# A change to a kernel

A Trainium2 kernel in raw Bass. Each change is traced through the code before it is run; then its result is given, and at the end why.

## The inputs

From the reference program:

~~~python
kernel_name = 'mk_conv_preact_d2_conv_nchw256_r4_df77d2'
~~~

The reference program's inputs, by name, type and shape:

~~~text
x: float32 [8, 64, 16, 16]
L0_conv_in_proj_w: float32 [324, 64]
L0_conv_conv_w: float32 [128, 4]
L0_conv_conv_b: float32 [128]
L0_conv_dt_bias: float32 [4]
L0_conv_A_log: float32 [4]
L0_conv_D: float32 [4]
L0_conv_norm_w: float32 [64]
L0_conv_out_proj_w: float32 [64, 128]
L0_conv_se_w1: float32 [16, 64]
L0_conv_se_b1: float32 [16]
L0_conv_se_w2: float32 [64, 16]
L0_conv_se_b2: float32 [64]
L1_conv_bn1_g: float32 [64]
L1_conv_bn1_b: float32 [64]
L1_conv_bn1_m: float32 [64]
L1_conv_bn1_v: float32 [64]
L1_conv_conv1_w: float32 [64, 64, 3, 3]
L1_conv_bn2_g: float32 [64]
L1_conv_bn2_b: float32 [64]
L1_conv_bn2_m: float32 [64]
L1_conv_bn2_v: float32 [64]
L1_conv_conv2_w: float32 [64, 64, 3, 3]
L1_conv_threshold: float32 [1]
~~~

## The kernel

This version passes the check below. Parts that the changes do not touch are left out, as marked.

~~~python
from contextlib import ExitStack
import numpy as np
import concourse.bass as bass
from concourse import mybir
ALU = mybir.AluOpType
ACT = mybir.ActivationFunctionType
AX = mybir.AxisListType
F32 = mybir.dt.float32
BF16 = mybir.dt.bfloat16
P = 128
BATCH, CH, SIDE = 8, 64, 16
TOK = SIDE * SIDE
HALF_B = BATCH // 2
COLS = HALF_B * TOK
BANK = 512
HEADS, HDIM, NST, TAPS = 4, 16, 32, 4
CHUNK = 64
TILES = BATCH * TOK // P
IH = TILES * HEADS
PSIDE = SIDE + 2
W33 = 9 * CH
PARTS = 3
GRP = 16
GROUPS = IH // GRP
SELK = 2 * PARTS * GRP
EPS = 1e-5
MAGIC = 1.5 * 2.0 ** 23
LEVELS = 255.0
_z = (1 + np.cos(np.pi * (np.arange(64) + 0.5) / 64)) / 18
_s = np.sqrt(_z)
SERIES = [float(c) for c in np.polyfit(_z, np.arctanh(_s) / _s, 6)]
V_CWX, V_CBX = 0, 4
V_CWB, V_CBB = 5, 9
V_CWC, V_CBC = 10, 14
V_D, V_NW = 15, 16
# ... lines 36 to 38 left out
V_TH = 27
V_DTB, V_ALOG = 28, 32
V_PAIR = 36
V_N = 36 + P
K_ID, K_HALF, K_ROW, K_ES, K_EM, K_DELTA, K_SEL = 0, 128, 256, 320, 448, 480, 544
K_N = 576
A_XS, A_B, A_C, A_DT, A_Z = 0, 128, 384, 640, 648
A_N = 776
B_Z0, B_X0, B_O1, B_O2, B_F1, B_F2 = 0, 128, 256, 384, 512, 544
B_N = 672
def build(nc, x, wa, wb, vec, cst, c1n, c1t, c2t, out):
    with ExitStack() as ctx:
        def sb(name, shape, dt=F32):
            return ctx.enter_context(nc.sbuf_tensor(name, shape, dt))
        def sem(name):
            return ctx.enter_context(nc.semaphore(name))
# ... lines 55 to 57 left out
        vc = sb("vc", [P, V_N])
# ... lines 59 to 75 left out
        xc = sb("xc", [P, HALF_B, TOK])
# ... lines 77 to 81 left out
        xtap1 = sb("xtap1", [P, TAPS - 1, 2, TOK])
# ... lines 83 to 113 left out
        sg0 = sb("sg0", [P, COLS])
        g0 = sb("g0", [P, COLS])
        yp = sb("yp", [P, TILES, CH])
        y1 = sb("y1", [P, COLS])
        yg = sb("yg", [P, COLS])
        ysq = sb("ysq", [P, COLS])
        ms = sb("ms", [P, TILES])
        sd = sb("sd", [P, TILES])
# ... lines 122 to 127 left out
        s4 = sb("s4", [P, HALF_B])
        ones = sb("ones", [P, 1])
        f1 = sb("f1", [32, HALF_B])
        sg = sb("sg", [P, HALF_B])
        x1 = sb("x1", [P, HALF_B, TOK])
        res = sb("res", [P, HALF_B, TOK])
        onep = sb("onep", [P, HALF_B])
        a4 = sb("a4", [P, HALF_B])
        b4 = sb("b4", [P, HALF_B])
        qab = sb("qab", [P, 2 * COLS])
        qa, qb = (qab[:, COLS * i:COLS * i + COLS].rearrange("p (b t) -> p b t", t=TOK) for i in range(2))
        xtap = (qab[:, 0:6 * TOK].rearrange("p (k b t) -> p k b t", k=TAPS - 1, t=TOK), xtap1)
        qc = sb("qc", [P, HALF_B, TOK])
        x0_sb = qc[:, :, :].rearrange("p b t -> p (b t)")
        h1 = sb("h1", [P, HALF_B, PSIDE, PSIDE], BF16)
        h2 = sb("h2", [P, HALF_B, PSIDE, PSIDE], BF16)
        o_sb = sb("o_sb", [P, HALF_B, TOK])
        preload = sb("preload", [P, 1])
        wk1 = sb("wk1", [P, 9, 2, CH], BF16)
        wk2 = sb("wk2", [P, 9, 2, CH], BF16)
        wst = sb("wst", [P, 4, 6])
        wmv = sb("wmv", [P, 2, 2])
# ... lines 150 to 153 left out
        ps = ctx.enter_context(nc.psum_tensor("ps", [P, 8, BANK], F32))
        XS, BB, CB, DTB, ZB, STAT, WARM = (0, 1), 2, 3, 4, (5, 6), 7, 6
        SPREAD, XTB = (2, 3), (0, 1)
        GB, BTB = (5, 6), 7
        Z0B, X0B = (5, 7), (6, 4)
        SB, YA, YI, OUT_T, SSQ, PO = (2, 3), (0, 1), (5, 6), (5, 6), (2, 3), (4, 7)
        SE, C1, C2 = (0, 1), (2, 3), (5, 6, 2)
        ld_x0, ld_x1, ld_wa, ld_vec, ld_cst, ld_wb = (sem(n) for n in ("ld_x0", "ld_x1", "ld_wa", "ld_vec", "ld_cst", "ld_wb"))
        ld_w1n, ld_w1t, ld_w2t = (sem(n) for n in ("ld_w1n", "ld_w1t", "ld_w2t"))
        st_out = sem("st_out")
        dve_step, pool_step = sem("dve_step"), sem("pool_step")
        zero_bf, zero_dam, zero_m_dve, zero_mm, zero_xdz, zero_h, zero_c, zero_conv, zero_wk = (
            sem(n) for n in ("zero_bf", "zero_dam", "zero_m_dve", "zero_mm", "zero_xdz", "zero_h", "zero_c", "zero_conv", "zero_wk"))
        sel_ready, delta_ready = sem("sel_ready"), sem("delta_ready")
        mv_ready, msq_ready, gm_ready, var_ready, rstd_ready, nbias_ready, u_dve, u_act = (
            sem(n) for n in ("mv_ready", "msq_ready", "gm_ready", "var_ready", "rstd_ready", "nbias_ready", "u_dve", "u_act"))
        xs_proj, b_proj, c_proj, dt_proj, z_proj, z0_proj, x0_proj = (
            sem(n) for n in ("xs_proj", "b_proj", "c_proj", "dt_proj", "z_proj", "z0_proj", "x0_proj"))
        x_tap, x_first_tap, x_conv1, b_tap, c_tap, x_conv, b_conv, c_conv, x_silu, b_silu, c_silu = (
            sem(n) for n in ("x_tap", "x_first_tap", "x_conv1", "b_tap", "c_tap", "x_conv", "b_conv", "c_conv", "x_silu", "b_silu", "c_silu"))
        a_ready, dt_arg, dt_neg, dt_exp, dt_ready, da_ready, parts_ready = (
            sem(n) for n in ("a_ready", "dt_arg", "dt_neg", "dt_exp", "dt_ready", "da_ready", "parts_ready"))
        row_ready, rows_sb, prow_ready, emr_ready, pt_ready, pt_sb = (
            sem(n) for n in ("row_ready", "rows_sb", "prow_ready", "emr_ready", "pt_ready", "pt_sb"))
        spread, scanned, le_ready = sem("spread"), sem("scanned"), sem("le_ready")
        silu_z, z0_silu, gate_sb, gated0 = sem("silu_z"), sem("z0_silu"), sem("gate_sb"), sem("gated0")
        g_ready, g_sb, m_dve, m_pool = sem("g_ready"), sem("g_sb"), sem("m_dve"), sem("m_pool")
        xt_ready, bt_ready, bt_sb, xd_ready, x2_ready = (
            sem(n) for n in ("xt_ready", "bt_ready", "bt_sb", "xd_ready", "x2_ready"))
        s_ready, h_ready, hb_dve, hb_act, yi_ready, yp_ready, ya_ready = (
            sem(n) for n in ("s_ready", "h_ready", "hb_dve", "hb_act", "yi_ready", "yp_ready", "ya_ready"))
        yg_ready, ysq_ready, out_t, ssq_ready, ms_ready, sd_ready, on_ready, o_ready = (
            sem(n) for n in ("yg_ready", "ysq_ready", "out_t", "ssq_ready", "ms_ready", "sd_ready", "on_ready", "o_ready"))
        g0_sum, osum_ready = sem("g0_sum"), sem("osum_ready")
        s4_ready, f1_ready, f1_sb, f2_ready, sg_ready, x1_ready = (
            sem(n) for n in ("s4_ready", "f1_ready", "f1_sb", "f2_ready", "sg_ready", "x1_ready"))
        relu1, h1_ready, conv1, relu2, h2_ready, conv2, o_done = (
            sem(n) for n in ("relu1", "h1_ready", "conv1", "relu2", "h2_ready", "conv2", "o_done"))
        a4_ready, aw_ready, w_mm, w_dve, w_act = (sem(n) for n in ("a4_ready", "aw_ready", "w_mm", "w_dve", "w_act"))
        std_ready, w_norm, w_int, wq_ready, bn_ready, norm_w_ready = (
            sem(n) for n in ("std_ready", "w_norm", "w_int", "wq_ready", "bn_ready", "norm_w_ready"))
        block = ctx.enter_context(nc.Block())
        tiles = [(j, b, k) for j in range(2) for b in range(2) for k in range(2)]
        def tile(j, b, k, h=0):
            return 8 * j + 4 * b + 2 * k + h
        def wide(ap, n):
            return ap.unsqueeze(2).broadcast_to([ap.shape[0], ap.shape[1], n])
        @block.sync
        def _(sp):
            sp.dma_start(x_sb[:, 0:2, :], x[:, 0:2, :]).then_inc(ld_x0, 16)
            sp.dma_start(vc[:, :], vec).then_inc(ld_vec, 16)
            sp.dma_start(wa_sb[:, :], wa).then_inc(ld_wa, 16)
            sp.dma_start(w2t[:, :], c2t).then_inc(ld_w2t, 16)
            sp.dma_start(w1t[:, :], c1t).then_inc(ld_w1t, 16)
            for m, bs in enumerate((slice(0, 2), slice(2, 3), slice(3, 4))):
                sp.wait_ge(o_done, m + 1)
                sp.dma_start(out[:, bs, :], o_sb[:, bs, :]).then_inc(st_out, 16)
            sp.wait_ge(st_out, 48)
        @block.tensor
        def _(pe):
            mul = nc.tensor.matmul
            def pair_stats(bank, col, turn):
                o = ps[:, bank, col:col + 2 * HALF_B].rearrange("p (b e) -> p b e", e=2)
                pe.wait_ge(mv_ready, turn)
                mul(o, pair, mv[:, :, :], start=True, stop=False)
                pe.wait_ge(msq_ready, turn)
                mul(o[:, :, 1], pair, msq[:, :], start=False, stop=True).then_inc(gm_ready, 1)
            def keep_warm(count, bank=WARM):
                for _ in range(count):
                    mul(ps[:, bank, :], zbf[:, 0:P], zbf[:, :], start=True, stop=True)
# ... lines 224 to 245 left out
            for m in range(2):
                mul(ps[:, XS[m], :], wa_sb[:, A_XS:A_XS + P], u[:, 2 * m:2 * m + 2, :], start=True, stop=True).then_inc(xs_proj, 1)
            pe.wait_ge(w_dve, 1)
            mul(ps[0:CH, STAT, 80:81], one_row, mxr[:, :], start=True, stop=True)
# ... lines 250 to 271 left out
            def spread_rows(g):
                if g >= 2:
                    pe.wait_ge(scanned, g - 1)
                j, i4 = divmod(g, 4)
                o = ps[:, SPREAD[g % 2], :].rearrange("p (b h t) -> p b h t", b=2, t=CHUNK)
                for head in range(HEADS):
                    last = mul(o[:, :, head, :], sel[:, HEADS * i4 + head, :], rows3[:, 2 * j:2 * j + 2, :], start=True, stop=True)
                last.then_inc(spread, 1)
            def inner_products(b, c):
                k, c2 = divmod(c, 2)
                return mul(ps[64 * c2:64 * c2 + 64, GB[b], 256 * k:256 * k + 256], bc[:, b, CHUNK * c:CHUNK * c + CHUNK],
                           cblk[:, b, c, :, :], start=True, stop=True)
            def x_to_tokens(j):
                pe.wait_ge(x_silu, 2 - j)
                for b in range(2):
                    for k in range(2):
                        col = P * (2 * b + k)
                        last = nc.tensor.transpose(ps[:, XTB[j], col:col + P], xc[:, 2 * j + b, P * k:P * k + P], ident)
                last.then_inc(xt_ready, 1)
            pe.wait_ge(rows_sb, 1)
            pe.wait_ge(b_tap, 4)
            spread_rows(0)
            def gate_z(m):
                mul(ps[:, Z0B[m], :], wb_sb[:, B_Z0:B_Z0 + P], u[:, 2 * m:2 * m + 2, :], start=True, stop=True).then_inc(z0_proj, 1)
            def gate_x(m):
                mul(ps[:, X0B[m], :], wb_sb[:, B_X0:B_X0 + P], u[:, 2 * m:2 * m + 2, :], start=True, stop=True).then_inc(x0_proj, 1)
            pe.wait_ge(ld_wb, 16)
            pe.wait_ge(silu_z, 1)
            gate_z(0)
            pe.wait_ge(c_conv, 1)
            spread_rows(1)
            pe.wait_ge(prow_ready, 1)
# ... lines 304 to 315 left out
            pe.wait_ge(z0_silu, 1)
            pe.wait_ge(c_silu, 4)
            pe.wait_ge(b_silu, 1)
            def inner_pair(part):
                b, c = divmod(2 * part, 4)
                inner_products(b, c)
                inner_products(b, c + 1).then_inc(g_ready, 1)
# ... lines 323 to 351 left out
            gate_x(1)
            def inside(j, b):
                for k in range(2):
                    for e in range(2):
                        for h in range(2):
                            for pr in range(2):
                                q0 = 64 * h + 32 * pr
                                i, head = tile(j, b, k, h), 2 * pr + e
                                col = P * (2 * b + k)
                                mul(ps[q0:q0 + 32, YA[j], col:col + P], xdz[:, i, head, :, :], mm[:, i, head, :, :],
                                    start=(b, k, e) == (0, 0, 0), stop=False)
            pe.wait_ge(xd_ready, 4)
            pe.wait_ge(m_dve, 1)
            pe.wait_ge(m_pool, 1)
            inside(0, 0)
            pe.wait_ge(m_dve, 2)
            pe.wait_ge(m_pool, 2)
            inside(0, 1)
            pe.wait_ge(gate_sb, 1)
            pe.wait_ge(hb_dve, 2)
            pe.wait_ge(hb_act, 2)
            pe.wait_ge(c_silu, 5)
            for j in range(2):
                for b in range(2):
                    for c in range(4):
                        k, c2 = divmod(c, 2)
                        col = P * (2 * b + k)
                        o = ps[64 * c2:64 * c2 + 64, YI[j], col:col + P]
                        if c == 0:
                            last = mul(o, zbf[:, 0:CHUNK], zbf[:, 0:P], start=True, stop=True)
                        else:
                            last = mul(o, csilu[:, b, CHUNK * c:CHUNK * c + CHUNK], hblk[:, c - 1, b, j, :, :], start=True, stop=True)
                last.then_inc(yi_ready, 1)
            def from_states(j):
                pe.wait_ge(yp_ready, j + 1)
                for b in range(2):
                    for k in range(2):
                        col = P * (2 * b + k)
                        i = tile(j, b, k)
                        last = mul(ps[:, YA[j], col:col + P], yp[:, i:i + 2, :].rearrange("p h e -> p (h e)"), ident,
                                   start=False, stop=(b, k) == (1, 1))
                last.then_inc(ya_ready, 1)
            pe.wait_ge(m_dve, 3)
            pe.wait_ge(m_pool, 3)
            inside(1, 0)
            from_states(0)
            pe.wait_ge(m_dve, 4)
            pe.wait_ge(m_pool, 4)
            inside(1, 1)
            pe.wait_ge(h_ready, 1)
            from_states(1)
            pe.wait_ge(gated0, 2)
            for m in range(2):
                mul(ps[:, PO[m], :], wb_sb[:, B_O1:B_O1 + P], g0[:, BANK * m:BANK * m + BANK], start=True, stop=False)
            pe.wait_ge(norm_w_ready, 1)
            pe.wait_ge(h_ready, 1)
            for j in range(2):
                pe.wait_ge(yp_ready, 2)
                pe.wait_ge(ysq_ready, j + 1)
                for t in range(4):
                    at = slice(BANK * j + P * t, BANK * j + P * t + P)
                    last = mul(ps[:, SSQ[j], P * t:P * t + P], ysq[:, at], half_ones, start=True, stop=True)
                last.then_inc(ssq_ready, 1)
                for t in range(4):
                    at = slice(BANK * j + P * t, BANK * j + P * t + P)
                    last = mul(ps[:, OUT_T[j], P * t:P * t + P], yg[:, at], wo2[:, :], start=True, stop=True)
                last.then_inc(out_t, 1)
            def out_sums(j):
                mul(ps[:, SE[j], 16:18], wb_sb[:, B_O1:B_O1 + P], g0s[:, 2 * j:2 * j + 2], start=True, stop=False)
                for b in range(2):
                    for k in range(2):
                        i = tile(j, b, k)
                        last = mul(ps[:, SE[j], 16 + b:17 + b], on[:, i:i + 2, :].rearrange("p h e -> p (h e)"), ones[:, :],
                                   start=False, stop=(b, k) == (1, 1))
                last.then_inc(osum_ready, 1)
            def back(j, t):
                i = 8 * j + 2 * t
                return mul(ps[:, PO[j], P * t:P * t + P], on[:, i:i + 2, :].rearrange("p h e -> p (h e)"), ident,
                           start=False, stop=(t == 3))
# ... lines 431 to 450 left out
            keep_warm(15)
            def conv(o, wk, src, bs):
                for tap in range(9):
                    dy, dx = divmod(tap, 3)
                    last = mul(o, wk[:, tap, :, :], src[:, bs, dy:dy + SIDE, dx:dx + SIDE], start=(tap == 0), stop=(tap == 8))
                return last
            pe.wait_ge(wq_ready, 2)
            for m in range(2):
                pe.wait_ge(h1_ready, m + 1)
                conv(ps[:, C1[m], :], wk1, h1, slice(2 * m, 2 * m + 2)).then_inc(conv1, 1)
            pe.wait_ge(wq_ready, 4)
            pe.wait_ge(h2_ready, 1)
            conv(ps[:, C2[0], :], wk2, h2, slice(0, 2)).then_inc(conv2, 1)
            pe.wait_ge(h2_ready, 2)
            for b in (2, 3):
                conv(ps[:, C2[b - 1], 0:TOK], wk2, h2, slice(b, b + 1)).then_inc(conv2, 1)
        @block.scalar
        def _(act):
# ... lines 469 to 474 left out
            go(cblk[:, :, :, :, :].rearrange("p b c q t -> p (b c) (q t)"),
               zbf[:, 0:4 * CHUNK].unsqueeze(1).broadcast_to([P, 8, 4 * CHUNK]), ACT.Copy).then_inc(zero_c, 1)
            go(hblk[:, :, :, :, :, :].rearrange("p c b j h e -> p (c b) (j h e)"),
               zbf[:, 0:4 * CH].unsqueeze(1).broadcast_to([P, 6, 4 * CH]), ACT.Copy).then_inc(zero_h, 1)
            act.wait_ge(ld_vec, 16)
            go(aexp[:, :], vc[:, V_ALOG:V_ALOG + HEADS], ACT.Exp).then_inc(a_ready, 1)
            act.wait_ge(nbias_ready, 1)
            for b in (1, 3):
                go(u[:, b, :], x_sb[:, b, :], ACT.Identity, scale=rstd[:, b:b + 1], bias=nbias[:, b:b + 1]).then_inc(u_act, 1)
            act.wait_ge(dt_neg, 1)
            go(dtb[:, :], dta[:, :], ACT.Exp).then_inc(dt_exp, 1)
            for m in range(2):
                act.wait_ge(xs_proj, m + 1)
                go(xc[:, 2 * m:2 * m + 2, :], ps[:, XS[m], :].rearrange("p (b t) -> p b t", b=2), ACT.Identity,
                   scale=vc[:, V_CWX + TAPS - 1:V_CWX + TAPS], bias=vc[:, V_CBX:V_CBX + 1])
            act.wait_ge(b_proj, 1)
            b_src = ps[:, BB, :].rearrange("p (b t) -> p b t", b=2)
            go(bc[:, :, :], b_src, ACT.Identity, scale=vc[:, V_CWB + TAPS - 1:V_CWB + TAPS], bias=vc[:, V_CBB:V_CBB + 1]).then_inc(b_tap, 1)
            go(btap[:, 0, :, :], b_src, ACT.Copy, scale=vc[:, V_CWB:V_CWB + 1]).then_inc(b_tap, 1)
            act.wait_ge(c_proj, 1)
            go(cc[:, :, :], ps[:, CB, :].rearrange("p (b t) -> p b t", b=2), ACT.Identity,
               scale=vc[:, V_CWC + TAPS - 1:V_CWC + TAPS], bias=vc[:, V_CBC:V_CBC + 1]).then_inc(c_tap, 1)
            act.wait_ge(w_dve, 2)
            go(sc[:, 25:26], sc[:, 24:25], ACT.Exp).then_inc(w_act, 1)
            act.wait_ge(zero_dam, 1)
            act.wait_ge(dt_ready, 1)
            for c2 in range(2):
                s = slice(64 * c2, 64 * c2 + 64)
                go(dam[s, IH * c2:IH * c2 + IH], dtp[s, :], ACT.Exp, scale=-1.0).then_inc(da_ready, 1)
            for k in range(1, TAPS - 1):
                go(btap[:, k, :, :], b_src, ACT.Copy, scale=vc[:, V_CWB + k:V_CWB + k + 1]).then_inc(b_tap, 1)
            for m in range(2):
                act.wait_ge(z_proj, m + 1)
                go(sz[:, BANK * m:BANK * m + BANK], ps[:, ZB[m], :], ACT.Silu).then_inc(silu_z, 1)
            def x_tap_of(m, k):
                go(xtap[m][:, k, :, :], ps[:, XS[m], :].rearrange("p (b t) -> p b t", b=2), ACT.Copy,
                   scale=vc[:, V_CWX + k:V_CWX + k + 1]).then_inc(x_tap, 1)
            x_tap_of(1, 0)
            x_tap_of(1, 1)
            x_tap_of(1, 2)
            act.wait_ge(b_conv, 1)
            go(bc[:, :, :], bc[:, :, :], ACT.Silu).then_inc(b_silu, 1)
            act.wait_ge(c_conv, 1)
            act.wait_ge(zero_c, 1)
            for q in range(4):
                s = slice(32 * q, 32 * q + 32)
                go(cblk[s, :, :, q, :], cc[s, :, :].rearrange("p b (c t) -> p b c t", t=CHUNK), ACT.Silu).then_inc(c_silu, 1)
            act.wait_ge(z0_proj, 1)
            go(sg0[:, 0:BANK], ps[:, Z0B[0], :], ACT.Silu).then_inc(z0_silu, 1)
            x_tap_of(0, 0)
            def x_silu_of(m, done):
                act.wait_ge(done, 1)
                go(xc[:, 2 * m:2 * m + 2, :], xc[:, 2 * m:2 * m + 2, :], ACT.Silu).then_inc(x_silu, 1)
            x_silu_of(1, x_conv1)
            act.wait_ge(pt_ready, 1)
            go(pt[:, :], ps[:, DTB, 384:384 + IH], ACT.Copy).then_inc(pt_sb, 1)
            go(eb[:, :], ps[:, DTB, 448:480], ACT.Copy).then_inc(pt_sb, 1)
            def g_out(b):
                act.wait_ge(g_ready, 2 * b + 2)
                o = gsb[:, :, :].rearrange("p (j b k h) t -> p b k h j t", j=2, b=2, k=2)[:, b]
                src = ps[:, GB[b], :].rearrange("p (k h j t) -> p k h j t", k=2, h=2, j=2)
                for k in range(2):
                    go(o[:, k], src[:, k], ACT.Copy).then_inc(g_sb, 1)
            g_out(0)
            go(csilu[:, :, :], cc[:, :, :], ACT.Silu).then_inc(c_silu, 1)
            x_silu_of(0, x_conv)
            g_out(1)
            act.wait_ge(bt_ready, 1)
            go(bt[:, :, :, :].rearrange("p c q n -> p (c q n)"), ps[:, BTB, :], ACT.Copy).then_inc(bt_sb, 1)
            for m in range(2):
                if m == 1:
                    act.wait_ge(z0_proj, 2)
                    go(sg0[:, BANK:COLS], ps[:, Z0B[1], :], ACT.Silu)
                act.wait_ge(x0_proj, m + 1)
                go(x0_sb[:, BANK * m:BANK * m + BANK], ps[:, X0B[m], :], ACT.Copy).then_inc(gate_sb, 1)
            act.wait_ge(h_ready, 1)
            act.wait_ge(zero_h, 1)
            for q in (2, 3):
                s = slice(32 * q, 32 * q + 32)
                go(hblk[s, :, :, q % 2, q // 2, :], hc[s, :, :, :], ACT.Copy).then_inc(hb_act, 1)
            go(preload[:, :], vc[:, V_V1:V_V1 + 1], ACT.Sqrt)
            def signed_weights(c, w, wk):
                act.wait_ge(zero_wk, 2)
                act.wait_ge(w_int, c + 1)
                for h in range(2):
                    s = slice(64 * h, 64 * h + 64)
                    go(wk[s, :, h, :], w[s, :].rearrange("p (a c) -> p a c", c=CH), ACT.Copy, scale=2.0, bias=-LEVELS).then_inc(wq_ready, 1)
            for j in range(2):
                act.wait_ge(yg_ready, j + 1)
# ... lines 564 to 568 left out
            for c, (w, ld) in enumerate(((w1t, ld_w1t), (w2t, ld_w2t))):
                act.wait_ge(ld, 16)
                go(w[:, :], w[:, :], ACT.Identity, scale=sc[:, 40 + c:41 + c], bias=sc[:, 44 + c:45 + c]).then_inc(w_norm, 1)
            go(preload[:, :], vc[:, V_V1:V_V1 + 1], ACT.Sigmoid)
            act.wait_ge(f1_ready, 1)
            go(f1[:, :], ps[0:32, SE[0], 0:4], ACT.Relu, scale=1.0 / TOK, bias=vc[0:32, V_SB1:V_SB1 + 1]).then_inc(f1_sb, 1)
            act.wait_ge(f2_ready, 1)
            go(sg[:, :], ps[:, SE[1], 0:4], ACT.Sigmoid, bias=vc[:, V_SB2:V_SB2 + 1]).then_inc(sg_ready, 1)
            signed_weights(0, w1t, wk1)
            act.wait_ge(a4_ready, 2)
            for b in (0, 2):
                go(qa[:, b, :], x1[:, b, :], ACT.Relu, scale=a4[:, b:b + 1], bias=b4[:, b:b + 1]).then_inc(relu1, 1)
            signed_weights(1, w2t, wk2)
            act.wait_ge(bn_ready, 1)
            for m in range(2):
                act.wait_ge(conv1, m + 1)
                go(qc[:, 2 * m:2 * m + 2, :], ps[:, C1[m], :].rearrange("p (b t) -> p b t", b=2), ACT.Relu,
                   scale=bnp[:, 2:3], bias=bnp[:, 3:4]).then_inc(relu2, 1)
        @block.vector
        def _(dve):
            n = [0]
            def seal(ins):
                n[0] += 1
                ins.then_inc(dve_step, 1)
                dve.wait_ge(dve_step, n[0])
            vec_ = nc.vector
            ts, tt, stt = vec_.tensor_scalar, vec_.tensor_tensor, vec_.scalar_tensor_tensor
            def channel_stats(turn):
                for b in range(HALF_B):
                    last = vec_.bn_aggr(mv[:, b, :], st[:, b, :])
                last.then_inc(mv_ready, 1)
                dve.wait_ge(mv_ready, turn)
                tt(msq[:, :], mv[:, :, 0], mv[:, :, 0], ALU.mult).then_inc(msq_ready, 1)
            def group_stats(bank, col, turn):
                g = ps[:, bank, col:col + 2 * HALF_B].rearrange("p (b e) -> p b e", e=2)
                dve.wait_ge(gm_ready, turn)
                seal(vec_.tensor_copy(gmean[:, :], g[:, :, 0]))
                seal(stt(gvar[:, :], gmean[:, :], -1.0, gmean[:, :], ALU.mult, ALU.mult))
                stt(gvar[:, :], g[:, :, 1], EPS, gvar[:, :], ALU.add, ALU.add).then_inc(var_ready, 1)
            def negative_bias(turn):
                dve.wait_ge(rstd_ready, turn)
                stt(nbias[:, :], gmean[:, :], -1.0, rstd[:, :], ALU.mult, ALU.mult).then_inc(nbias_ready, 1)
                dve.wait_ge(nbias_ready, turn)
# ... lines 612 to 655 left out
            seal(stt(dtp[:, :], dtp[:, :], SERIES[2], dtz[:, :], ALU.add, ALU.mult))
            tt(sc[:, 8:9], sc[:, 2:3], vc[:, V_TH:V_TH + 1], ALU.is_gt)
            ts(sc[:, 24:25], sc[:, 2:3], vc[:, V_TH:V_TH + 1], -1.0, ALU.subtract, ALU.mult)
            seal(stt(dtp[:, :], dtp[:, :], SERIES[3], dtz[:, :], ALU.add, ALU.mult))
            tt(sc[:, 9:10], wmv[:, 0, 0:1], sc[:, 8:9], ALU.mult)
# ... lines 661 to 663 left out
            seal(stt(dtp[:, :], dtp[:, :], SERIES[-1], dta[:, :], ALU.add, ALU.mult))
            seal(stt(dt[:, :], dtp[:, :], 2.0, dtx[:, :], ALU.mult, ALU.add))
            dve.wait_ge(a_ready, 1)
            tt(dtp[:, :].rearrange("p (i h) -> p i h", h=HEADS), dt[:, :].rearrange("p (i h) -> p i h", h=HEADS),
               aexp[:, :].unsqueeze(1).broadcast_to([P, TILES, HEADS]), ALU.mult).then_inc(dt_ready, 1)
            def c_earlier_tap(k):
                d = TAPS - 1 - k
                return stt(cc[:, :, d:], ps[:, CB, :].rearrange("p (b t) -> p b t", b=2)[:, :, 0:TOK - d],
                           vc[:, V_CWC + k:V_CWC + k + 1], cc[:, :, d:], ALU.mult, ALU.add)
            def x_later_tap(k):
                d = TAPS - 1 - k
                return stt(xc[:, 0:2, d:], ps[:, XS[0], :].rearrange("p (b t) -> p b t", b=2)[:, :, 0:TOK - d],
                           vc[:, V_CWX + k:V_CWX + k + 1], xc[:, 0:2, d:], ALU.mult, ALU.add)
            def parts(step):
                for c2 in range(2):
                    s = slice(64 * c2, 64 * c2 + 64)
                    d = dam[s, IH * c2:IH * c2 + IH].rearrange("p (g e) -> p g e", e=GRP)
                    r3 = rem[s, :].rearrange("p (g e) -> p g e", e=GRP)
                    if step == 0:
                        ins = vec_.tensor_copy(damp[s, :, c2, 0, :], d)
                    elif step == 1:
                        ins = tt(r3, d, damp[s, :, c2, 0, :], ALU.subtract)
                    elif step == 2:
                        ins = vec_.tensor_copy(damp[s, :, c2, 1, :], r3)
                    else:
                        ins = tt(damp[s, :, c2, 2, :], r3, damp[s, :, c2, 1, :], ALU.subtract).then_inc(parts_ready, 1)
                return ins
            dve.wait_ge(zero_dam, 1)
            dve.wait_ge(c_tap, 1)
            seal(c_earlier_tap(0))
            dve.wait_ge(da_ready, 2)
# ... lines 695 to 709 left out
            ts(emr[:, :], cs[:, K_EM:K_EM + 32], prow[:, CHUNK - 1:CHUNK], None, ALU.mult).then_inc(emr_ready, 1)
            c_earlier_tap(2).then_inc(c_conv, 1)
            seal(tt(sc[:, 6:8], sc[:, 6:8], wmv[:, :, 1], ALU.add))
            ts(sc[:, 16:18], sc[:, 6:8], sc[:, 8:9], float(W33), ALU.mult, ALU.mult).then_inc(w_dve, 1)
            def products(g):
                dve.wait_ge(spread, g + 1)
                dst = ell[:, g // 4, g % 4, :, :, :].rearrange("p b h t -> p (b h t)")
                vec_.tensor_tensor_scan(dst, ps[:, SPREAD[g % 2], :], delta[:, :], 0.0, ALU.mult, ALU.add).then_inc(scanned, 1)
            def chunk_decays(j):
                dve.wait_ge(scanned, 4 * j + 4)
                return vec_.tensor_copy(l_end[:, 8 * j:8 * j + 8, :].rearrange("p (b i) h -> p b i h", b=2),
                                        ell[:, j, :, :, :, CHUNK - 1].rearrange("p i b h -> p b i h"))
            dve.wait_ge(delta_ready, 1)
            for g in range(4):
                products(g)
            dve.wait_ge(w_mm, 4)
            vec_.tensor_copy(sc[:, 18:20], ps[:, STAT, 112:114]).then_inc(w_dve, 1)
            products(4)
            products(5)
            dve.wait_ge(x_first_tap, 1)
            seal(x_later_tap(1))
            products(6)
            x_later_tap(2).then_inc(x_conv, 1)
            dt_v = dt[:, :].rearrange("p (i r e) -> p i r e", r=2, e=2)
            xdz_v = xdz[:, :, :, :, :].rearrange("p i (r e) a d -> p i r e a d", e=2)
            def dt_x(j):
                dve.wait_ge(xt_ready, 2 - j)
                src = ps[:, XTB[j], :].rearrange("p (i r e d) -> p i r e d", r=2, e=2, d=HDIM)
                for e in range(2):
                    i8 = slice(8 * j, 8 * j + 8)
                    tt(xdz_v[:, i8, :, e, e, :], src[:, :, :, e, :],
                       dt_v[:, i8, :, e].unsqueeze(3).broadcast_to([P, 8, 2, HDIM]), ALU.mult).then_inc(xd_ready, 1)
            products(7)
            chunk_decays(0)
            dve.wait_ge(zero_xdz, 1)
            dt_x(1)
            chunk_decays(1).then_inc(le_ready, 1)
            dt_x(0)
            dve.wait_ge(scanned, 8)
            dve.wait_ge(xd_ready, 4)
            dve.wait_ge(le_ready, 1)
            l_end_v = l_end[:, :, :].rearrange("p i (r e) -> p i r e", e=2)
            x2_v = x2[:, :, :, :].rearrange("p i (r e) d -> p i r e d", e=2)
            for e in range(2):
                tt(x2_v[:, :, :, e, :], xdz_v[:, :, :, e, e, :], l_end_v[:, :, :, e].unsqueeze(3).broadcast_to([P, TILES, 2, HDIM]),
                   ALU.mult).then_inc(x2_ready, 1)
            def blocks(j, b):
                i4 = slice(8 * j + 4 * b, 8 * j + 4 * b + 4)
                g = gsb[0:64, i4, :].unsqueeze(2).broadcast_to([64, 4, HEADS, CHUNK])
                tt(mm[0:64, i4, :, 0, :], ell[0:64, j, :, b, :, :], g, ALU.mult).then_inc(m_dve, 1)
            dve.wait_ge(zero_mm, 1)
            dve.wait_ge(zero_m_dve, 1)
            dve.wait_ge(g_sb, 4)
            blocks(0, 0)
            blocks(0, 1)
            dve.wait_ge(s_ready, 1)
            dve.wait_ge(pt_sb, 2)
            sa = ps[:, SB[0], 0:256].rearrange("p (k b e) -> p k b e", k=2, b=2)
            sbk = ps[:, SB[1], 0:128].rearrange("p (b e) -> p b e", b=2)
            ebv = eb[:, :].rearrange("p (b c h) -> p b c h", b=2, c=4)
            def decay(dst, src, c):
                for b in range(2):
                    last = tt(dst[:, b, :].rearrange("p (h e) -> p h e", e=HDIM), src[:, b, :].rearrange("p (h e) -> p h e", e=HDIM),
                              wide(ebv[:, b, c, :], HDIM), ALU.mult)
                seal(last)
# ... lines 775 to 781 left out
            for q in (0, 1):
                s = slice(32 * q, 32 * q + 32)
                vec_.tensor_copy(hblk[s, :, :, q % 2, q // 2, :], hc[s, :, :, :]).then_inc(hb_dve, 1)
            def decayed(j):
                dve.wait_ge(yi_ready, j + 1)
                tt(yp[:, 8 * j:8 * j + 8, :].rearrange("p i (h e) -> p (i h) e", e=HDIM),
                   ps[:, YI[j], :].rearrange("p (i e) -> p i e", e=HDIM), wide(pt[:, 32 * j:32 * j + 32], HDIM),
                   ALU.mult).then_inc(yp_ready, 1)
            def gated_y(j):
                at = slice(BANK * j, BANK * j + BANK)
                dve.wait_ge(ya_ready, j + 1)
                seal(stt(y1[:, at], xc[:, 2 * j:2 * j + 2, :].rearrange("p b t -> p (b t)"), vc[:, V_D:V_D + 1], ps[:, YA[j], :],
                         ALU.mult, ALU.add))
                tt(yg[:, at], y1[:, at], sz[:, at], ALU.mult).then_inc(yg_ready, 1)
            def integer_weights(c, w):
                dve.wait_ge(w_norm, c + 1)
                seal(ts(w[:, :], w[:, :], 1.0, -1.0, ALU.min, ALU.max))
                seal(ts(w[:, :], w[:, :], 1.0, LEVELS / 2, ALU.add, ALU.mult))
                ts(w[:, :], w[:, :], MAGIC, MAGIC, ALU.add, ALU.subtract).then_inc(w_int, 1)
            blocks(1, 0)
            vec_.memset(wk2[:, :, :, :], 0.0).then_inc(zero_wk, 1)
            decayed(0)
            decayed(1)
            blocks(1, 1)
            gated_y(0)
            vec_.memset(wk1[:, :, :, :], 0.0).then_inc(zero_wk, 1)
            gated_y(1)
            dve.wait_ge(gated0, 2)
            vec_.tensor_reduce(g0s[:, :], g0[:, :].rearrange("p (b t) -> p b t", b=HALF_B), AX.X, ALU.add).then_inc(g0_sum, 1)
            for j in range(2):
                at = slice(8 * j, 8 * j + 8)
                dve.wait_ge(ssq_ready, j + 1)
                ts(ms[:, at], ps[:, SSQ[j], :].rearrange("p (i e) -> p i e", e=CH)[:, :, 0], 1.0 / CH, EPS,
                   ALU.mult, ALU.add).then_inc(ms_ready, 1)
                dve.wait_ge(sd_ready, j + 1)
                seal(vec_.reciprocal(r0[:, at], sd[:, at]))
                seal(tt(rt[:, at], ms[:, at], r0[:, at], ALU.mult))
                seal(tt(rt[:, at], rt[:, at], r0[:, at], ALU.mult))
                seal(ts(rt[:, at], rt[:, at], -0.5, 1.5, ALU.mult, ALU.add))
                seal(tt(rr[:, at], rt[:, at], r0[:, at], ALU.mult))
                dve.wait_ge(out_t, j + 1)
                tt(on[:, at, :], ps[:, OUT_T[j], :].rearrange("p (i e) -> p i e", e=CH), wide(rr[:, at], CH), ALU.mult).then_inc(on_ready, 1)
            dve.wait_ge(osum_ready, 2)
            for j in range(2):
                last = vec_.tensor_copy(s4[:, 2 * j:2 * j + 2], ps[:, SE[j], 16:18])
            last.then_inc(s4_ready, 1)
            integer_weights(0, w1t)
            dve.wait_ge(sg_ready, 1)
            def residual(b):
                if b % 2 == 0:
                    dve.wait_ge(o_ready, b // 2 + 1)
                stt(x1[:, b, :], ps[:, PO[b // 2], TOK * (b % 2):TOK * (b % 2) + TOK], sg[:, b:b + 1], x_sb[:, b, :],
                    ALU.mult, ALU.add).then_inc(x1_ready, 1)
            residual(0)
# ... lines 836 to 876 left out
        def _(pool):
            n = [0]
            def seal(ins):
                n[0] += 1
                ins.then_inc(pool_step, 1)
                pool.wait_ge(pool_step, n[0])
            gp = nc.gpsimd
# ... lines 884 to 905 left out
            pool.wait_ge(zero_xdz, 1)
            for k in range(TAPS - 1):
                d = TAPS - 1 - k
                pool.wait_ge(b_tap, k + 2)
                ins = gp.tensor_tensor(bc[:, :, d:], bc[:, :, d:], btap[:, k, :, 0:TOK - d], ALU.add)
                if k < TAPS - 2:
                    seal(ins)
                else:
                    ins.then_inc(b_conv, 1)
            pool.wait_ge(b_conv, 1)
            for i, (m, k) in enumerate(((1, 0), (1, 1), (1, 2), (0, 0))):
                d = TAPS - 1 - k
                pool.wait_ge(x_tap, i + 1)
                at = slice(2 * m, 2 * m + 2)
                src = xtap[m][:, k, :, 0:TOK - d]
                ins = gp.tensor_tensor(xc[:, at, d:], xc[:, at, d:], src, ALU.add)
                if m == 0:
                    ins.then_inc(x_first_tap, 1)
                elif k == TAPS - 2:
                    ins.then_inc(x_conv1, 1)
                else:
                    seal(ins)
            pool.wait_ge(x_first_tap, 1)
            def blocks(j, b):
                i4 = slice(8 * j + 4 * b, 8 * j + 4 * b + 4)
                g = gsb[64:P, i4, :].unsqueeze(2).broadcast_to([64, 4, HEADS, CHUNK])
                gp.tensor_tensor(mm[64:P, i4, :, 1, :], ell[64:P, j, :, b, :, :], g, ALU.mult).then_inc(m_pool, 1)
            pool.wait_ge(g_sb, 4)
            for unit in range(4):
                pool.wait_ge(scanned, 4 * (unit // 2) + 4)
                if unit > 0:
                    pool.wait_ge(m_pool, unit)
                blocks(unit // 2, unit % 2)
            pool.wait_ge(m_pool, 4)
            pool.wait_ge(gate_sb, 2)
            for m in range(2):
                at = slice(BANK * m, BANK * m + BANK)
                gp.tensor_tensor(g0[:, at], sg0[:, at], x0_sb[:, at], ALU.mult).then_inc(gated0, 1)
                pool.wait_ge(gated0, m + 1)
            pool.wait_ge(ld_vec, 16)
            pool.wait_ge(ld_wb, 16)
            gp.tensor_scalar(wo2[:, :], wb_sb[:, B_O2:B_O2 + P], vc[:, V_NW:V_NW + 1], None, ALU.mult).then_inc(norm_w_ready, 1)
            pool.wait_ge(norm_w_ready, 1)
            seal(gp.memset(h1[:, :, :, :], 0.0))
# ... lines 950 to 1004 left out
def twice(w):
    k, n = w.shape
    o = np.zeros((2, k, 2, n), w.dtype)
    o[0, :, 0] = w
    o[1, :, 1] = w
    return o.reshape(2 * k, 2 * n)
def kernel(x, L0_conv_in_proj_w, L0_conv_conv_w, L0_conv_conv_b, L0_conv_dt_bias, L0_conv_A_log, L0_conv_D, L0_conv_norm_w,
# ... lines 1012 to 1037 left out
    for col, s, rep in ((V_CWX, slice(0, 64), 2), (V_CWB, slice(64, 96), 4), (V_CWC, slice(96, 128), 4)):
        vec[:, col:col + TAPS] = np.tile(cw[s], (rep, 1))
        vec[:, col + TAPS] = np.tile(cb[s], rep)
    vec[:, V_D] = np.tile(np.repeat(np.asarray(L0_conv_D), HDIM), 2)
    for col, a in ((V_NW, L0_conv_norm_w), (V_G1, L1_conv_bn1_g), (V_B1, L1_conv_bn1_b), (V_M1, L1_conv_bn1_m),
                   (V_V1, L1_conv_bn1_v), (V_G2, L1_conv_bn2_g), (V_B2, L1_conv_bn2_b), (V_M2, L1_conv_bn2_m),
                   (V_V2, L1_conv_bn2_v), (V_SB2, L0_conv_se_b2)):
        vec[:, col] = np.tile(np.asarray(a), 2)
    vec[0:32, V_SB1] = np.tile(np.asarray(L0_conv_se_b1), 2)
# ... lines 1047 to 1052 left out
    arrays = {
        "x_in": np.asarray(x).reshape(2, HALF_B, CH, TOK).transpose(0, 2, 1, 3).reshape(P, HALF_B, TOK),
        "wa_in": wa, "wb_in": wb, "vec_in": vec, "cst_in": constants(),
        "c1n_in": np.tile(w1.reshape(CH, W33), (2, 1)),
        "c1t_in": np.tile(w1.transpose(1, 2, 3, 0).reshape(CH, W33), (2, 1)),
        "c2t_in": np.tile(w2.transpose(1, 2, 3, 0).reshape(CH, W33), (2, 1)),
# ... lines 1059 to 1061 left out
    args = [nc.dram_tensor(k, a.shape, F32, kind="ExternalInput").ap() for k, a in arrays.items()]
    out = nc.dram_tensor("out", (P, HALF_B, TOK), F32, kind="ExternalOutput").ap()
# ... lines 1064 to 1067 left out
~~~

## The check

Each version is built for the chip and then run in the instruction-level simulator with its race detector on. The run must end, and the outputs must be finite and agree with the reference within bounds. A version can fail by a data race, a semaphore race, a deadlock, NaN or inf, wrong values, a read of memory that it has not written, or a refusal by the build. The simulator fills memory that was never written with NaN and refuses most reads of bytes that still belong to an earlier tile.

## Change 1, to the kernel above

~~~diff
--- before.py
+++ after.py
@@ -134,9 +134,9 @@
         onep = sb("onep", [P, HALF_B])
         a4 = sb("a4", [P, HALF_B])
         b4 = sb("b4", [P, HALF_B])
-        qab = sb("qab", [P, 2 * COLS])
-        qa, qb = (qab[:, COLS * i:COLS * i + COLS].rearrange("p (b t) -> p b t", t=TOK) for i in range(2))
-        xtap = (qab[:, 0:6 * TOK].rearrange("p (k b t) -> p k b t", k=TAPS - 1, t=TOK), xtap1)
+        qa = sb("qa", [P, HALF_B, TOK])
+        qb = sb("qb", [P, HALF_B, TOK])
+        xtap0 = qb[:, 0:2, :]
         qc = sb("qc", [P, HALF_B, TOK])
         x0_sb = qc[:, :, :].rearrange("p b t -> p (b t)")
         h1 = sb("h1", [P, HALF_B, PSIDE, PSIDE], BF16)
@@ -169,8 +169,8 @@
             sem(n) for n in ("mv_ready", "msq_ready", "gm_ready", "var_ready", "rstd_ready", "nbias_ready", "u_dve", "u_act"))
         xs_proj, b_proj, c_proj, dt_proj, z_proj, z0_proj, x0_proj = (
             sem(n) for n in ("xs_proj", "b_proj", "c_proj", "dt_proj", "z_proj", "z0_proj", "x0_proj"))
-        x_tap, x_first_tap, x_conv1, b_tap, c_tap, x_conv, b_conv, c_conv, x_silu, b_silu, c_silu = (
-            sem(n) for n in ("x_tap", "x_first_tap", "x_conv1", "b_tap", "c_tap", "x_conv", "b_conv", "c_conv", "x_silu", "b_silu", "c_silu"))
+        x_last_tap, x_tap0, x_tap1, x_two_taps, x_conv0, x_conv1, b_tap, c_tap, b_conv, c_conv, x_silu, b_silu, c_silu = (
+            sem(n) for n in ("x_last_tap", "x_tap0", "x_tap1", "x_two_taps", "x_conv0", "x_conv1", "b_tap", "c_tap", "b_conv", "c_conv", "x_silu", "b_silu", "c_silu"))
         a_ready, dt_arg, dt_neg, dt_exp, dt_ready, da_ready, parts_ready = (
             sem(n) for n in ("a_ready", "dt_arg", "dt_neg", "dt_exp", "dt_ready", "da_ready", "parts_ready"))
         row_ready, rows_sb, prow_ready, emr_ready, pt_ready, pt_sb = (
@@ -364,9 +364,6 @@
             pe.wait_ge(m_dve, 1)
             pe.wait_ge(m_pool, 1)
             inside(0, 0)
-            pe.wait_ge(m_dve, 2)
-            pe.wait_ge(m_pool, 2)
-            inside(0, 1)
             pe.wait_ge(gate_sb, 1)
             pe.wait_ge(hb_dve, 2)
             pe.wait_ge(hb_act, 2)
@@ -391,10 +388,13 @@
                         last = mul(ps[:, YA[j], col:col + P], yp[:, i:i + 2, :].rearrange("p h e -> p (h e)"), ident,
                                    start=False, stop=(b, k) == (1, 1))
                 last.then_inc(ya_ready, 1)
+            pe.wait_ge(m_dve, 2)
+            pe.wait_ge(m_pool, 2)
+            inside(0, 1)
+            from_states(0)
             pe.wait_ge(m_dve, 3)
             pe.wait_ge(m_pool, 3)
             inside(1, 0)
-            from_states(0)
             pe.wait_ge(m_dve, 4)
             pe.wait_ge(m_pool, 4)
             inside(1, 1)
@@ -486,7 +486,7 @@
             for m in range(2):
                 act.wait_ge(xs_proj, m + 1)
                 go(xc[:, 2 * m:2 * m + 2, :], ps[:, XS[m], :].rearrange("p (b t) -> p b t", b=2), ACT.Identity,
-                   scale=vc[:, V_CWX + TAPS - 1:V_CWX + TAPS], bias=vc[:, V_CBX:V_CBX + 1])
+                   scale=vc[:, V_CWX + TAPS - 1:V_CWX + TAPS], bias=vc[:, V_CBX:V_CBX + 1]).then_inc(x_last_tap, 1)
             act.wait_ge(b_proj, 1)
             b_src = ps[:, BB, :].rearrange("p (b t) -> p b t", b=2)
             go(bc[:, :, :], b_src, ACT.Identity, scale=vc[:, V_CWB + TAPS - 1:V_CWB + TAPS], bias=vc[:, V_CBB:V_CBB + 1]).then_inc(b_tap, 1)
@@ -506,12 +506,9 @@
             for m in range(2):
                 act.wait_ge(z_proj, m + 1)
                 go(sz[:, BANK * m:BANK * m + BANK], ps[:, ZB[m], :], ACT.Silu).then_inc(silu_z, 1)
-            def x_tap_of(m, k):
-                go(xtap[m][:, k, :, :], ps[:, XS[m], :].rearrange("p (b t) -> p b t", b=2), ACT.Copy,
-                   scale=vc[:, V_CWX + k:V_CWX + k + 1]).then_inc(x_tap, 1)
-            x_tap_of(1, 0)
-            x_tap_of(1, 1)
-            x_tap_of(1, 2)
+            for k in range(TAPS - 1):
+                go(xtap1[:, k, :, :], ps[:, XS[1], :].rearrange("p (b t) -> p b t", b=2), ACT.Copy,
+                   scale=vc[:, V_CWX + k:V_CWX + k + 1]).then_inc(x_tap1, 1)
             act.wait_ge(b_conv, 1)
             go(bc[:, :, :], bc[:, :, :], ACT.Silu).then_inc(b_silu, 1)
             act.wait_ge(c_conv, 1)
@@ -521,7 +518,8 @@
                 go(cblk[s, :, :, q, :], cc[s, :, :].rearrange("p b (c t) -> p b c t", t=CHUNK), ACT.Silu).then_inc(c_silu, 1)
             act.wait_ge(z0_proj, 1)
             go(sg0[:, 0:BANK], ps[:, Z0B[0], :], ACT.Silu).then_inc(z0_silu, 1)
-            x_tap_of(0, 0)
+            go(xtap0[:, :, :], ps[:, XS[0], :].rearrange("p (b t) -> p b t", b=2), ACT.Copy,
+               scale=vc[:, V_CWX + 2:V_CWX + 3]).then_inc(x_tap0, 1)
             def x_silu_of(m, done):
                 act.wait_ge(done, 1)
                 go(xc[:, 2 * m:2 * m + 2, :], xc[:, 2 * m:2 * m + 2, :], ACT.Silu).then_inc(x_silu, 1)
@@ -537,7 +535,7 @@
                     go(o[:, k], src[:, k], ACT.Copy).then_inc(g_sb, 1)
             g_out(0)
             go(csilu[:, :, :], cc[:, :, :], ACT.Silu).then_inc(c_silu, 1)
-            x_silu_of(0, x_conv)
+            x_silu_of(0, x_conv0)
             g_out(1)
             act.wait_ge(bt_ready, 1)
             go(bt[:, :, :, :].rearrange("p c q n -> p (c q n)"), ps[:, BTB, :], ACT.Copy).then_inc(bt_sb, 1)
@@ -670,7 +668,7 @@
                 d = TAPS - 1 - k
                 return stt(cc[:, :, d:], ps[:, CB, :].rearrange("p (b t) -> p b t", b=2)[:, :, 0:TOK - d],
                            vc[:, V_CWC + k:V_CWC + k + 1], cc[:, :, d:], ALU.mult, ALU.add)
-            def x_later_tap(k):
+            def x_earlier_tap(k):
                 d = TAPS - 1 - k
                 return stt(xc[:, 0:2, d:], ps[:, XS[0], :].rearrange("p (b t) -> p b t", b=2)[:, :, 0:TOK - d],
                            vc[:, V_CWX + k:V_CWX + k + 1], xc[:, 0:2, d:], ALU.mult, ALU.add)
@@ -720,16 +718,18 @@
                 return vec_.tensor_copy(l_end[:, 8 * j:8 * j + 8, :].rearrange("p (b i) h -> p b i h", b=2),
                                         ell[:, j, :, :, :, CHUNK - 1].rearrange("p i b h -> p b i h"))
             dve.wait_ge(delta_ready, 1)
-            for g in range(4):
-                products(g)
+            products(0)
+            products(1)
+            dve.wait_ge(x_last_tap, 1)
+            seal(x_earlier_tap(0))
+            products(2)
+            products(3)
+            x_earlier_tap(1).then_inc(x_two_taps, 1)
             dve.wait_ge(w_mm, 4)
             vec_.tensor_copy(sc[:, 18:20], ps[:, STAT, 112:114]).then_inc(w_dve, 1)
             products(4)
             products(5)
-            dve.wait_ge(x_first_tap, 1)
-            seal(x_later_tap(1))
             products(6)
-            x_later_tap(2).then_inc(x_conv, 1)
             dt_v = dt[:, :].rearrange("p (i r e) -> p i r e", r=2, e=2)
             xdz_v = xdz[:, :, :, :, :].rearrange("p i (r e) a d -> p i r e a d", e=2)
             def dt_x(j):
@@ -739,10 +739,10 @@
                     i8 = slice(8 * j, 8 * j + 8)
                     tt(xdz_v[:, i8, :, e, e, :], src[:, :, :, e, :],
                        dt_v[:, i8, :, e].unsqueeze(3).broadcast_to([P, 8, 2, HDIM]), ALU.mult).then_inc(xd_ready, 1)
-            products(7)
-            chunk_decays(0)
             dve.wait_ge(zero_xdz, 1)
             dt_x(1)
+            chunk_decays(0)
+            products(7)
             chunk_decays(1).then_inc(le_ready, 1)
             dt_x(0)
             dve.wait_ge(scanned, 8)
@@ -761,7 +761,6 @@
             dve.wait_ge(zero_m_dve, 1)
             dve.wait_ge(g_sb, 4)
             blocks(0, 0)
-            blocks(0, 1)
             dve.wait_ge(s_ready, 1)
             dve.wait_ge(pt_sb, 2)
             sa = ps[:, SB[0], 0:256].rearrange("p (k b e) -> p k b e", k=2, b=2)
@@ -798,13 +797,12 @@
                 seal(ts(w[:, :], w[:, :], 1.0, -1.0, ALU.min, ALU.max))
                 seal(ts(w[:, :], w[:, :], 1.0, LEVELS / 2, ALU.add, ALU.mult))
                 ts(w[:, :], w[:, :], MAGIC, MAGIC, ALU.add, ALU.subtract).then_inc(w_int, 1)
-            blocks(1, 0)
-            vec_.memset(wk2[:, :, :, :], 0.0).then_inc(zero_wk, 1)
+            blocks(0, 1)
             decayed(0)
             decayed(1)
+            blocks(1, 0)
             blocks(1, 1)
             gated_y(0)
-            vec_.memset(wk1[:, :, :, :], 0.0).then_inc(zero_wk, 1)
             gated_y(1)
             dve.wait_ge(gated0, 2)
             vec_.tensor_reduce(g0s[:, :], g0[:, :].rearrange("p (b t) -> p b t", b=HALF_B), AX.X, ALU.add).then_inc(g0_sum, 1)
@@ -821,6 +819,8 @@
                 seal(tt(rr[:, at], rt[:, at], r0[:, at], ALU.mult))
                 dve.wait_ge(out_t, j + 1)
                 tt(on[:, at, :], ps[:, OUT_T[j], :].rearrange("p (i e) -> p i e", e=CH), wide(rr[:, at], CH), ALU.mult).then_inc(on_ready, 1)
+            for wk in (wk1, wk2):
+                vec_.memset(wk[:, :, :, :], 0.0).then_inc(zero_wk, 1)
             dve.wait_ge(osum_ready, 2)
             for j in range(2):
                 last = vec_.tensor_copy(s4[:, 2 * j:2 * j + 2], ps[:, SE[j], 16:18])
@@ -913,19 +913,19 @@
                 else:
                     ins.then_inc(b_conv, 1)
             pool.wait_ge(b_conv, 1)
-            for i, (m, k) in enumerate(((1, 0), (1, 1), (1, 2), (0, 0))):
+            for k in range(TAPS - 1):
                 d = TAPS - 1 - k
-                pool.wait_ge(x_tap, i + 1)
-                at = slice(2 * m, 2 * m + 2)
-                src = xtap[m][:, k, :, 0:TOK - d]
-                ins = gp.tensor_tensor(xc[:, at, d:], xc[:, at, d:], src, ALU.add)
-                if m == 0:
-                    ins.then_inc(x_first_tap, 1)
-                elif k == TAPS - 2:
+                pool.wait_ge(x_tap1, k + 1)
+                ins = gp.tensor_tensor(xc[:, 2:4, d:], xc[:, 2:4, d:], xtap1[:, k, :, 0:TOK - d], ALU.add)
+                if k < TAPS - 2:
+                    seal(ins)
+                else:
                     ins.then_inc(x_conv1, 1)
-                else:
-                    seal(ins)
-            pool.wait_ge(x_first_tap, 1)
+            pool.wait_ge(x_conv1, 1)
+            pool.wait_ge(x_tap0, 1)
+            pool.wait_ge(x_two_taps, 1)
+            gp.tensor_tensor(xc[:, 0:2, 1:], xc[:, 0:2, 1:], xtap0[:, :, 0:TOK - 1], ALU.add).then_inc(x_conv0, 1)
+            pool.wait_ge(x_conv0, 1)
             def blocks(j, b):
                 i4 = slice(8 * j + 4 * b, 8 * j + 4 * b + 4)
                 g = gsb[64:P, i4, :].unsqueeze(2).broadcast_to([64, 4, HEADS, CHUNK])
~~~

### Trace

1. Hunks in order.
   - `qab` splits into `qa` and `qb`. `xtap0 = qb[:, 0:2, :]` replaces `xtap[0]`.
   - Semaphores `x_tap`, `x_first_tap`, `x_conv` give way to `x_last_tap`, `x_tap0`, `x_tap1`, `x_two_taps`, `x_conv0`.
   - Tensor: `inside(0, 1)` and its waits move behind the `YI` products, and `from_states(0)` moves before `inside(1, 0)`.
   - Scalar: `x_last_tap` increments, three `x_tap1` taps, one `x_tap0` tap with column `V_CWX + 2`, and `x_silu_of(0, x_conv0)`.
   - Vector: `x_earlier_tap(0)` and `(1)` are spread among `products`, `dt_x(1)` comes before `products(7)`, `blocks(0, 1)` is later, and the `wk1`/`wk2` memsets are later.
   - Pool: three adds on `xc[:, 2:4]`, then one on `xc[:, 0:2]`.

2. Space and names. `qab` held 2048 fp32 columns; `qa` and `qb` hold 1024 each, so the total does not grow. `qa[:, b, :]` in the Relu keeps its shape. Every printed use of a removed semaphore is rewritten. Some users of `qb` are left out. The first printed write of `xtap0` is the Scalar copy, and its only printed read follows `pool.wait_ge(x_tap0, 1)`.

3. Arithmetic of the m=0 convolution. The identity activation gives tap 3 plus bias. Vector adds tap 0 with d=3 and tap 1 with d=2. Pool adds tap 2 with d=1: `xc[:, 0:2, 1:] += xtap0[:, :, 0:TOK - 1]`, scaled by `V_CWX + 2`. All four taps appear exactly once. For m=1, k=0,1,2 use d=3,2,1 on `xtap1`, again complete.

4. Who orders the read-modify-writes of `xc[:, 0:2]`? Scalar writes it and increments `x_last_tap` to 1. Vector waits for 1, and both increments come from one strict FIFO engine, so the m=1 increment cannot come first. `x_earlier_tap(0)` is sealed through `dve_step`, so `x_earlier_tap(1)` reads landed data. It raises `x_two_taps`, Pool waits for that, adds, and raises `x_conv0`, and Scalar waits for that before the Silu. The chain is closed at every link.

5. The same for `xc[:, 2:4]`. Pool waits `x_tap1` 1, 2, 3. These increments follow the m=1 identity write in Scalar's FIFO. The first two adds are sealed and the third raises `x_conv1`. Vector works on batches 0:2 meanwhile, and those bytes are disjoint.

6. Bank 0, `XS[0]`. Previously Vector waited `x_first_tap`, which lay behind Scalar's `(0, 0)` copy from that bank. Now Scalar's `xtap0` copy and both `x_earlier_tap` calls read bank 0. Does anything order them? `x_earlier_tap(0)` waits only `x_last_tap`, and the copy waits only `z0_proj` and what precedes it in its queue. Nothing orders this pair. No byte of the bank changes, so no value depends on the order in a memory-race sense. The Trainium skill's PSUM page says, however, that a Scalar read and a Vector read in one bank and quadrant in the same cycle collide on silicon. This stays open as a risk: whether the race detector counts two reads as a conflict is not shown by the printed lines.

7. Who next writes bank 0? `x_to_tokens(0)` waits `x_silu` 2, which follows `x_conv0`, hence both `x_tap0` and `x_two_taps`. Both readers have finished. Bank 1 is rewritten behind `x_silu` 1, after the three `x_tap1` copies in FIFO order.

8. Does the Vector reordering deadlock? `products(2)` and `(3)` need `spread` 3 and 4, and `spread_rows(2)` and `(3)` need `scanned` 1 and 2, raised by `products(0)` and `(1)`. Those stand before `x_earlier_tap(0)`, whose wait is met early. Pool's wait on `x_two_taps` then needs only `products(3)`.

9. `dt_x(1)` now waits `xt_ready` 1 with only seven scans done. `x_to_tokens(1)` needs `x_silu` 1, so `x_conv1`, which needs no scan. `spread_rows(7)` needs `scanned` 6, available after `products(5)`. The Tensor order in the left-out lines is not visible. A cycle through the scans would need a wait on `scanned` 8 ahead of `x_to_tokens(1)`, and no printed line gives one. `chunk_decays(0)` needs `scanned` 4, already met. `xd_ready` still reaches 2 then 4, and `le_ready` still follows both decay copies.

10. Tensor tail by hand. `inside(0, 0)` needs `m_dve` 1 and `m_pool` 1, and Vector's `blocks(0, 0)` is still before the state recurrence. The `YI` products need `hb_dve` 2, issued before the moved `blocks(0, 1)`. Then Vector does `blocks(0, 1)` (`m_dve` 2), `decayed(0)` and `decayed(1)`. Tensor raises `yi_ready` 1 and 2 before waiting on `m_dve` 2, so neither side blocks.

11. `from_states(0)` needs `yp_ready` 1, from `decayed(0)`, which needs no later Tensor work. `m_dve` 3 and 4 come from `blocks(1, 0)` and `blocks(1, 1)` after `decayed(1)`. `gated_y(0)` needs `ya_ready` 1, already issued on the Tensor side. No cycle appears. Pool emits its four units behind `g_sb` 4 and `scanned` 4 and 8.

12. PSUM accumulation. The bank 0 group begins with `start=(b, k, e) == (0, 0, 0)` in each of four quadrants. `YI` has its own starts, but in banks 5 and 6, and a start clears only its own bank. So `inside(0, 1)` and `from_states(0)` still find correct bits. `YI` may overwrite banks 5 and 6: `m_dve` 1 implies `g_sb` 4, and `gate_sb` 1 closes Scalar's read of bank 6. Neither wait was removed. `gated_y(0)` reads bank 0 behind `ya_ready` 1 while `inside(1, 0)` writes bank 1.

13. Weight memsets. Both `zero_wk` increments now follow the `on` loop. `signed_weights` waits for 2, and before it Scalar needs `f1_ready` and `f2_ready`, which need `s4_ready` after those memsets. `osum_ready` depends on `on_ready` and `g0_sum`, both already issued. Zeroing order is irrelevant because Scalar waits for both.

14. Weighing. Value, semaphore and byte-ordering chains all close. The riskiest new data access is Pool's add on `xc[:, 0:2, 1:]`, closed by `pool.wait_ge(x_two_taps, 1)` with `pool.wait_ge(x_tap0, 1)`. The one residue is the unordered pair of reads of bank 0, which could be reported as a bank conflict. Being read against read, it changes no data in the simulator's memory. The forecast is a pass, with a data-race report as the main alternative.

Verdict before the run: it passes the check (chance of passing: 71 in 100).

### Result

The version failed with a data race.

~~~text
PsumBankConflict: PSUM bank conflict (core 0): DVE READ(ps) and the earlier Activation READ(ps) both use PSUM bank 0, partitions 0-31, and nothing orders them: the earlier instruction is Activation instruction #32 and engine DVE is only synchronized with Activation instructions through #21.
Prior Instruction I-539 : ACT Activation out=[dt.float32@qb_set:[[1024, 128], [1, 512]]] in=[dt.float32@ps_set:[[4096, 128], [1, 512]], 0, dt.float32@vc_set+2:[[164, 128], [1, 1]], 0] func=ActivationFunctionType.Copy  update:S[x_tap0]++1
Current Instruction I-727 : DVE TensorScalarPtr wait:S[x_last_tap]>=1 out=[dt.float32@xc_set+3:[[1024, 128], [256, 2], [1, 253]]] in=[dt.float32@ps_set:[[4096, 128], [256, 2], [1, 253]], dt.float32@vc_set:[[164, 128], [1, 1]], dt.float32@xc_set+3:[[1024, 128], [256, 2], [1, 253]]] op0=AluOpType.mult reverse0=False op1=AluOpType.add reverse1=False apply_transpose=False is_tensor_scalar_addr=False is_scalar_tensor_tensor=True is_tensor_tensor_scan=False negate_second_output=False  update:S[dve_step]++1
~~~

## Trying a fix

Step 6 found it: Activation #32 (I-539), the `xtap0` copy raising `x_tap0`, and DVE I-727, `x_earlier_tap(0)`, read bank 0 unordered; `x_last_tap` covers Activation only through #21. Vector must wait for `x_tap0`, which also covers `x_earlier_tap(1)`; delaying Scalar instead risks left-out Tensor dependencies.

~~~diff
--- before.py
+++ after.py
@@ -722,4 +722,5 @@
             products(1)
             dve.wait_ge(x_last_tap, 1)
+            dve.wait_ge(x_tap0, 1)
             seal(x_earlier_tap(0))
             products(2)
~~~

Both Vector reads of bank 0 now follow Scalar's last read of it, and no arithmetic or storage changes. The new risk is a cycle: `x_tap0` needs `b_conv`, `c_conv` and `z0_proj`, whose printed producers need no scan beyond `products(1)`. Left-out Pool lines before `b_conv` could still hide a dependency, and a later fault of the reordered tail could now show, but both look less likely than a pass. Chance of passing: 84 in 100.

The patched version passed the check.

The run confirms that waiting for `x_tap0` removes the conflict and no second fault shows; the patched version was not run on a chip. It cures the fault, giving up any overlap of the `xtap0` copy with `products(2)` and `products(3)`. "`x_last_tap` covers Activation only through #21" is false: counted back from #32, #21 is the first `sz` Silu, reached through `products(1)`; `x_last_tap` 1 covers #11. "Scalar's last read of it" holds only for the `XS[0]` data: the `f1` activation reads bank 0 again later, as `SE[0]`. The objection to delaying Scalar guessed at left-out lines.

## Why change 1 failed

The deciding rule is in the message and in the Trainium skill's PSUM page: two engines may not access one bank and quadrant at the same time, reads against reads included. The old kernel was protected by `dve.wait_ge(x_first_tap, 1)`: Pool raised it after Scalar's `(0, 0)` copy, before `x_later_tap(1)`. A chip would be harmed if the reads overlap: the page reports `PSUM_COLLISION`, status 1004 and mostly wrong data.

The trace in hindsight. Step 6 correctly wrote "Nothing orders this pair", but left open "whether the race detector counts two reads as a conflict". Step 14 dismissed it: "Being read against read, it changes no data in the simulator's memory." That assumed a bank conflict matters only through changed bytes. The PSUM page cited in step 6 names reads against reads, and the check reported this bank conflict as a data race. The printed code pointed to the fault: none of the printed Vector waits before `x_earlier_tap(0)` reaches the copy.

Step 4's "The chain is closed at every link" holds for the bytes of `xc`, but says nothing of the bank both engines read. Step 12 says that `gate_sb` 1 closes Scalar's read of bank 6; the first `gate_sb` increment follows the copy from `X0B[0]`, which is bank 6, so that holds.

To carry over. When a change replaces a wait by one on an earlier event, whichever engine raises it, list every access that another engine makes between the two events to a PSUM bank used after the wait. Treat two unordered accesses by different engines to one bank and quadrant as a fault, reads against reads included, even though no byte changes.
